# A change to a kernel

A Trainium2 kernel in raw Bass. Each change is traced through the code before it is run; then its result is given, and at the end why.

## The inputs

From the reference program:

~~~python
kernel_name = 'mk_flamingo_gated_d4_seqx_r8_a27d3c'
~~~

The reference program's inputs, by name, type and shape:

~~~text
x: float32 [32, 128, 128]
ctx_1024: float32 [32, 128, 128]
mask_BxSxS2_ff0: float32 [32, 128, 128]
mask_BxS2_ik0: int32 [32, 128]
g_xattn: float32 [4]
g_ffn: float32 [4]
L0_xattn_wq: float32 [128, 128]
L0_xattn_bq: float32 [128]
L0_xattn_wk: float32 [128, 128]
L0_xattn_bk: float32 [128]
L0_xattn_wv: float32 [128, 128]
L0_xattn_bv: float32 [128]
L0_xattn_wo: float32 [128, 128]
L0_xattn_bo: float32 [128]
L0_ffn_w1: float32 [512, 128]
L0_ffn_w2: float32 [128, 512]
L1_ffn_w_gate: float32 [512, 128]
L1_ffn_w_up: float32 [512, 128]
L1_ffn_w_down: float32 [128, 512]
L2_xattn_w_q: float32 [128, 128]
L2_xattn_w_kv: float32 [128, 16]
L2_xattn_w_concat: float32 [128, 128]
L2_ffn_switch_w: float32 [128, 8]
L2_ffn_switch_b: float32 [8]
L2_ffn_w1: float32 [8, 128, 512]
L2_ffn_b1: float32 [8, 512]
L2_ffn_w2: float32 [8, 512, 128]
L2_ffn_b2: float32 [8, 128]
L3_xattn_WQ: float32 [128, 128]
L3_xattn_WK: float32 [128, 128]
L3_xattn_WV: float32 [128, 128]
L3_xattn_WO: float32 [128, 128]
L3_ffn_W_exp: float32 [128, 512]
L3_ffn_b_exp: float32 [512]
L3_ffn_up_weights: float32 [9, 256, 2, 2]
L3_ffn_up_bias: float32 [512]
L3_ffn_down_weights: float32 [9, 256, 2, 2]
L3_ffn_W_con: float32 [512, 128]
L3_ffn_b_con: float32 [128]
L3_ffn_down_bias: float32 [128]
~~~

## The kernel

This version passes the check below. Parts that the changes do not touch are left out, as marked.

~~~python
from contextlib import ExitStack
import concourse.bass as bass
from concourse import mybir
ALU = mybir.AluOpType
ACT = mybir.ActivationFunctionType
AX = mybir.AxisListType
F32 = mybir.dt.float32
BF16 = mybir.dt.bfloat16
F16 = mybir.dt.float16
I32 = mybir.dt.int32
P = 128
NT = 32
NH, DH = 16, 8
NG, HG = 4, 4
NPART = 3
HR = 32
QT = 4
NQ = NT // QT
NP = NT // 2
HID = 512
NC = HID // P
NE = 8
NS = NT + NE
GC = 8
RW = P + 1
REGION = NT * P
ROWS = NE * REGION + NE * P
RING = 8
STAGES = 9
EPS = 1e-5
MAGIC = 1.5 * 2.0 ** 23
HALF_ZERO = 1536.0
TO_HALF = MAGIC + 0x6600
QMAX = 127.0
NEG = -1e9
SCORE_SCALE = DH ** -0.5
L1_SCALE = P ** -0.5
LOOP_FROM = 4
LAST_PHASE = "F3"
ORDER = ["L0", "F0", "L1", "F1", "L2", "F2", "L3", "F3"]
def gated_layers(nc, A, out, q_scratch, v_scratch, o_scratch, slot_in, slot_out):
    phases = ORDER[:ORDER.index(LAST_PHASE) + 1]
    ctx = ExitStack()
    with ctx:
        def sb(name, shape, dt=F32):
            return ctx.enter_context(nc.sbuf_tensor(name, shape, dt))
        def sem(name):
            return ctx.enter_context(nc.semaphore(name))
        bank_pair = [ctx.enter_context(nc.psum_tensor(f"bank{2 * i}{2 * i + 1}", [P, 2, 512], F32)) for i in range(4)]
# ... lines 50 to 57 left out
        mean = sb("mean", [P, NT])
        rstd = sb("rstd", [P, NT])
        shift = sb("shift", [P, NT])
        var_a = sb("var_a", [P, NT])
        var_b = sb("var_b", [P, NT])
# ... lines 63 to 129 left out
        VALS = 2 * QT
        VW = 32
# ... lines 132 to 152 left out
        route_m = sb("route_m", [P, 2, NT])
        ring = late[:, 0:RING * RW].rearrange("p (n d) -> p n d", d=RW)
        at = 1056
        off_max, gate_exp = (late[:, at + i * NT * NE:at + (i + 1) * NT * NE].rearrange("p (t e) -> p t e", e=NE)
# ... lines 157 to 174 left out
        slot_space = q_one[:, 1, :, :].rearrange("p i f -> p (i f)")
        slot_x = slot_space[:, 0:RING * RW].rearrange("p (n d) -> p n d", d=RW)
        slot_y = slot_space[:, 3 * HID:4 * HID].rearrange("p (n d) -> p n d", d=P)
        zeros = sb("zeros", [P, RW])
# ... lines 179 to 187 left out
        expert_rows = nc.dram_tensor("expert_rows", (ROWS, RW), F32).ap()
        token_rows = nc.dram_tensor("token_rows", (1 + NT * P + NS * P, P), F32).ap()
        s = {}
        def shared_name(name):
            phase, _, signal = name.partition("_")
            if phase in ("a", "L1", "F3") and signal in ("xn", "xt", "xe"):
                return "tile_" + signal, ("a", "L1", "F3").index(phase) * NT
            if name in ("L1_ex", "F3_ge"):
                return "tile_act", (phase == "F3") * NT
            if name in ("L1_pv", "F3_yp"):
                return "tile_out", (phase == "F3") * NT
            if name in ("L1_res", "F3_res"):
                return "tile_res", (phase == "F3") * NT
            if name in ("a_qp", "F3_hp"):
                return "tile_proj", (phase == "F3") * NT
            if phase in ("F0", "F1"):
                return "bit_" + signal, (phase == "F1" and signal != "hm") * NT
            return name, 0
        def S(name):
            name = shared_name(name)[0]
            if name not in s:
                s[name] = sem(name)
            return s[name]
        def wait(eng, name, value):
            if not isinstance(value, int) or value > 0:
                eng.wait_ge(S(name), value + shared_name(name)[1])
                if not isinstance(value, int) and eng.engine in (nc.sync.engine, nc.gpsimd.engine):
                    eng.sem_inc(S("sp_passed" if eng.engine == nc.sync.engine else "pool_passed"), 1)
        def up_to(value, most):
            return min(value, most) if isinstance(value, int) else value
        def live(u, n=NT):
            return not isinstance(u, int) or 0 <= u < n
        def each_tile(eng, body, lead=1, tail=1, n=NT, loop_from=LOOP_FROM):
            for t in range(-lead, loop_from):
                body(t, t % 2)
            loop_to = n - max(2, 2 * ((lead + 1) // 2))
            with eng.Fori(loop_from, loop_to - 1, 2) as i:
                body(i, 0)
                body(i + 1, 1)
            for t in range(loop_to, n + tail):
                body(t, t % 2)
        def tile_of(buf, t):
            return buf[:, bass.ds(t * P, P)]
        def column(buf, t):
            return buf[:, bass.ds(t, 1)]
        def over_blocks(ap, n):
            return ap.unsqueeze(1).broadcast_to([ap.shape[0], n, ap.shape[1]])
        ATT = {"L0": dict(number=0, gate=0, lag=4), "L2": dict(number=1, gate=2, lag=2),
               "L3": dict(number=2, gate=3, lag=2)}
        STATS_BEFORE = {"L0": 1, "L2": 5, "L3": 7}
        NORMS = {"L0": 1, "L2": 5, "L3": 6}
        X_LEAD = 10
        R_XN, R_XT, R_LG, R_HOT, R_RANK, R_ROW = 6, 7, 8, 11, 13, 14
        def iterations(layer):
            return range(-X_LEAD, NT + (R_ROW - QT + 1 if layer == "L2" else ATT[layer]["lag"]))
        def quad_done(t, after):
            return (t - after) // QT if (t - after) % QT == 0 and 0 <= (t - after) // QT < NQ else None
        def quad(t, lead):
            return (t + lead) // QT if (t + lead) % QT == 0 and 0 <= t + lead < NT else None
        def past(eng, name, n):
            if n > 0:
                eng.wait_ge(S(name), n)
        def bit_pairs(layer):
            return NP if layer == "F1" else 0
        def low_halves(ap):
            return ap.bitcast(F16).rearrange("p (f two) -> p two f", two=2)[:, 0, :]
        SET_IDENT, SET_VALS = 5, 9
        block = ctx.enter_context(nc.Block())
        @block.sync
        def _(sp):
            tok = "b s d -> s b d"
            for c in range(4):
                b = slice(8 * c, 8 * c + 8)
                sp.dma_start(x[:, 1024 * c:1024 * c + 1024].rearrange("p (b d) -> p b d", d=P),
                             A["x"][b].rearrange(tok)).then_inc(S("x_in"), 16)
                if c == 0:
                    sp.dma_start(l0_nat[:, 0, :], A["L0_xattn_wq"]).then_inc(S("w_l0"), 16)
                    sp.dma_start(l0_nat[:, 1, :], A["L0_xattn_wk"]).then_inc(S("w_l0"), 16)
                    sp.dma_start(l0_nat[:, 2, :], A["L0_xattn_wv"]).then_inc(S("w_l0"), 16)
                    sp.dma_start(l0_nat[:, 3, :], A["L0_xattn_wo"]).then_inc(S("w_l0"), 16)
            for c in range(4):
                b = slice(8 * c, 8 * c + 8)
                sp.dma_start(context[:, 1024 * c:1024 * c + 1024].rearrange("p (b d) -> p b d", d=P),
                             A["ctx_1024"][b].rearrange(tok)).then_inc(S("ctx_in"), 16)
            def l0_rows():
                for t in iterations("L0"):
                    u = t - 2
                    if live(u):
                        wait(sp, "t_on", u + 1)
                        sp.dma_start(o_scratch[u].rearrange("h i d -> i h d"),
                                     o_tok[:, u % 2, :].rearrange("i (h d) -> i h d", d=DH)
                                     ).then_inc(S(f"L0_oo{u % 2}"), 16)
                    u = t - 3
                    if live(u):
                        wait(sp, f"L0_oo{u % 2}", 16 * (u // 2 + 1))
# ... lines 283 to 318 left out
            if "F2" in phases:
                sp.wait_ge(S("zero_set"), 1)
                n = ROWS // P // NE
                for i in range(NE):
                    sp.dma_start(expert_rows[i * n * P:(i + 1) * n * P, :].rearrange("(r p) d -> p r d", p=P),
                                 over_blocks(zeros[:, :], n)).then_inc(S("zeroed"), 16)
            if "L2" in phases:
                sp.wait_ge(S("L1_pv"), NT)
                sp.dma_start(moe_w1.rearrange("d (e f) -> d e f", e=NE), A["L2_ffn_w1"].rearrange("e d f -> d e f")
                             ).then_inc(S("w_exp"), 16)
            if "F2" in phases:
                sp.wait_ge(S("R_slots"), 1)
                for c in range(2):
                    sp.wait_ge(S(f"scattered_{c}"), 16 * NT // 2)
                for s_no in range(NS):
                    if s_no >= RING:
                        sp.wait_ge(S(f"G_back{s_no % 4}"), 16 * ((s_no - RING) // 4 + 1))
                    past(sp, f"G_in{s_no % 2}", 16 * (s_no // 2))
                    row = sp.value_load(row_int[0:1, s_no:s_no + 1], min_val=0, max_val=ROWS - P)
                    sp.dma_start(slot_x[:, s_no % RING, :], expert_rows[bass.ds(row, P), :]
                                 ).then_inc(S(f"G_in{s_no % 2}"), 16)
                for i in range(4):
                    sp.wait_ge(S(f"G_back{i}"), 16 * NS // 4)
                for c in range(NT // GC):
                    sp.dma_start(shared[:, c * GC * P:(c + 1) * GC * P].rearrange("p (t d) -> p t d", d=P),
                                 token_rows[1 + c * GC * P:1 + (c + 1) * GC * P, :].rearrange("(t p) d -> p t d", p=P)
                                 ).then_inc(S(f"gathered_{c}"), 16)
            done = {"L0": "L0_res", "F0": "F0_res", "L1": "L1_res", "F1": "F1_res", "L2": "L2_res",
                    "F2": "B_res", "L3": "L3_res", "F3": "F3_res"}[LAST_PHASE]
            before = 0
            if LAST_PHASE in ("L0", "L2", "L3"):
                done, before = "t_res", NT * ATT[LAST_PHASE]["number"]
            def store(t, p):
                u = t - 1
                if live(u):
                    wait(sp, done, u + 1 + before)
                    sp.dma_start(out[bass.ds(u, 1)].rearrange("u s d -> (u s) d"),
                                 tile_of(x, u)).then_inc(S("stored"), 16)
            each_tile(sp, store)
            sp.wait_ge(S("stored"), 16 * NT)
        @block.gpsimd
        def _(pool):
            n_set = 0
            def const(ins):
                nonlocal n_set
                n_set += 1
                ins.then_inc(S("pool_set"), 1)
            def settle():
                pool.wait_ge(S("pool_set"), n_set)
# ... lines 368 to 401 left out
            def keep_ctxT(t, p):
                if live(t + 2):
                    wait(pool, "a_cs", t + 3)
                    pool.tensor_copy(tile_of(contextT, t + 2), oT[:, p, :]).then_inc(S("a_ctxT"), 1)
            each_tile(pool, keep_ctxT, lead=2)
            pool.wait_ge(S("bo"), 1)
# ... lines 408 to 411 left out
            def butterfly_weights(n):
                src = A["L3_ffn_up_weights"][n] if n < STAGES else A["L3_ffn_down_weights"][2 * STAGES - 1 - n]
                pool.dma_start(bf_w[:, n % 2, :],
                               src.rearrange("k i j -> (k i j)").unsqueeze(0).broadcast_to([P, 1024])
                               ).then_inc(S(f"bf_in{n % 2}"), 16)
            def butterfly(n):
# ... lines 418 to 425 left out
                    def half(buf, i):
                        return buf.rearrange("p m (n two s) -> p two m n s", two=2, s=w_n)[:, i]
                    def tmp(i):
                        return bf_t[:, i, :].rearrange("p (m n s) -> p m n s", m=m, s=w_n)
                    def wgt(c):
                        return wv[:, c].unsqueeze(1).broadcast_to([P, m, HID // 2 // w_n, w_n])
# ... lines 432 to 436 left out
                    def half(buf, i):
                        return buf.rearrange("p (n two s) -> p two n s", two=2, s=w_n)[:, i]
                    def tmp(i):
                        return bf_t[:, i, 0:HID // 2].rearrange("p (n s) -> p n s", s=w_n)
                    def wgt(c):
                        return wv[:, c]
                    a_in, b_in = half(bf_dn[:, src], 0), half(bf_dn[:, src], 1)
                    a_out, b_out = half(bf_dn[:, dst], 0), half(bf_dn[:, dst], 1)
                    order = (0, 2, 1, 3)
                for i, (c, d) in enumerate(zip(order, (a_in, b_in, a_in, b_in))):
                    last = pool.tensor_tensor(tmp(i), d, wgt(c), ALU.mult)
                    last.then_inc(S("bf_step"), 1)
                step = 6 * n + 4
                pool.wait_ge(S("bf_step"), step)
                pool.tensor_tensor(a_out, tmp(0), tmp(1), ALU.add).then_inc(S("bf_step"), 1)
                pool.tensor_tensor(b_out, tmp(2), tmp(3), ALU.add).then_inc(S("bf_step"), 1)
                step = 6 * n + 6
                pool.wait_ge(S("bf_step"), step)
                pool.sem_inc(S("bf_used"), 1)
                if n + 2 < 2 * STAGES:
                    butterfly_weights(n + 2)
            if "F3" in phases:
                pool.wait_ge(S("w_f3"), 16 * 2)
                pool.wait_ge(S("con_T"), 1)
                pool.wait_ge(S("wq_ready"), 5)
            if "F2" in phases:
                n_link = 1
                def link(ins):
                    nonlocal n_link
                    n_link += 1
                    ins.then_inc(S("pool_link"), 1)
                    pool.wait_ge(S("pool_link"), n_link)
                def norm_of_quad(c):
                    at = slice(QT * c, QT * c + QT)
                    pool.wait_ge(S("stats"), NT * 5 + QT * (c + 1))
                    link(pool.tensor_tensor(var_b[:, at], stats[:, at, 1], stats[:, at, 4], ALU.subtract))
                    link(pool.tensor_tensor(spread, var_b[:, at], var_b[:, at], ALU.mult))
                    link(pool.tensor_tensor(var_a[:, at], stats[:, at, 2], stats[:, at, 5], ALU.add))
                    link(pool.tensor_scalar(var_a[:, at], var_a[:, at], 4.0 / P, 4.0 * EPS, ALU.mult, ALU.add))
                    link(pool.tensor_tensor(var_b[:, at], var_a[:, at], spread, ALU.add))
                    link(pool.tensor_tensor(var_a[:, at], var_b[:, at], minus_half[:, :], ALU.pow))
                    link(pool.tensor_scalar(rstd[:, at], var_a[:, at], 2.0, 0.0, ALU.mult, ALU.add))
                    link(pool.tensor_tensor(twice_mean, stats[:, at, 1], stats[:, at, 4], ALU.add))
                    link(pool.tensor_scalar(twice_mean, twice_mean, -1.0, 0.0, ALU.mult, ALU.add))
                    link(pool.tensor_tensor(shift[:, at], twice_mean, var_a[:, at], ALU.mult))
                    pool.sem_inc(S("R_norm"), 1)
                def rows_of_quad(c):
                    pool.wait_ge(S("R_cnt"), c + 1)
                    first = starts_0[:, :] if c == 0 else starts[:, QT, :]
                    link(pool.tensor_copy(starts[:, 0, :], first))
                    for j in range(QT):
                        link(pool.tensor_tensor(starts[:, j + 1, :], starts[:, j, :], ranks[:, c % 2, 1, j, :], ALU.add))
                    link(pool.tensor_tensor(dest[:, c % 2, :, :], ranks[:, c % 2, 0, :, :], starts[:, 0:QT, :], ALU.add))
                    link(pool.tensor_tensor(dest[:, c % 2, :, :], dest[:, c % 2, :, :], hot[:, c % 2, :, :], ALU.mult))
                    pool.sem_inc(S("R_start"), 1)
                def scatter(c):
                    if c == 0:
                        pool.wait_ge(S("zeroed"), 16 * NE)
                    pool.wait_ge(S("R_xn"), QT * (c + 1))
                    first = c % 2 * QT
                    past(pool, f"scattered_{c % 2}", 16 * QT * (c // 2))
                    link(pool.iota(ring[:, first:first + QT, P:RW], [[P, QT], [1, 1]], base=1 + QT * P * c,
                                   channel_multiplier=1, allow_small_or_imprecise_dtypes=True))
                    pool.wait_ge(S("R_dest"), c + 1)
                    for t in range(QT * c, QT * c + QT):
                        pool.indirect_dma_start(
                            out=expert_rows, out_offset=bass.IndirectOffsetOnAxis(ap=dest_int[:, t:t + 1], axis=0),
                            in_=ring[:, t % RING, :], in_offset=None).then_inc(S(f"scattered_{c % 2}"), 16)
                for c in range(NQ + 2):
                    if c < NQ:
                        norm_of_quad(c)
                    if c >= 2:
                        rows_of_quad(c - 2)
                        scatter(c - 2)
                for s_no in range(NS):
                    pool.wait_ge(S("G_yo"), s_no + 1)
                    pool.indirect_dma_start(
                        out=token_rows, out_offset=bass.IndirectOffsetOnAxis(
                            ap=slot_row_int[:, s_no:s_no + 1], axis=0),
                        in_=slot_y[:, s_no % 4, :], in_offset=None).then_inc(S(f"G_back{s_no % 4}"), 16)
                if "F3" in phases:
                    butterfly_weights(0)
                    butterfly_weights(1)
                    for n in range(STAGES):
                        butterfly(n)
            if "F3" in phases:
                for n in range(STAGES, 2 * STAGES):
                    butterfly(n)
        @block.scalar
        def _(act):
            def row(name):
                return A[name].unsqueeze(0).broadcast_to([P, A[name].shape[0]])
            act.dma_start(gates[:, 0:4], row("g_xattn")).then_inc(S("gates_in"), 16)
            act.dma_start(gates[:, 4:8], row("g_ffn")).then_inc(S("gates_in"), 16)
            act.dma_start(bq_row[:, :], row("L0_xattn_bq")).then_inc(S("bias_in"), 16)
            act.dma_start(bv_row[:, :], row("L0_xattn_bv")).then_inc(S("bias_in"), 16)
            act.dma_start(bo_row[:, :], row("L0_xattn_bo")).then_inc(S("bias_in"), 16)
            act.dma_start(bk_row[:, :], row("L0_xattn_bk")).then_inc(S("bias_in"), 16)
            act.dma_start(quant_src[:, 0, :].rearrange("p (c d) -> p c d", d=P),
                          A["L0_ffn_w1"].rearrange("(c p) d -> p c d", p=P)).then_inc(S("w_f0"), 16)
            act.dma_start(quant_src[:, 2, :], A["L0_ffn_w2"]).then_inc(S("w_f0"), 16)
            act.dma_start(l2_wq[:, :], A["L2_xattn_w_q"]).then_inc(S("w_att"), 16)
            for i in range(2):
                act.dma_start(l2_wkv[:, i, :].rearrange("p (h d) -> p h d", d=DH),
                              A["L2_xattn_w_kv"][:, i * DH:(i + 1) * DH].unsqueeze(1).broadcast_to([P, NH, DH])
                              ).then_inc(S("w_att"), 16)
            act.dma_start(l2_wo[:, :], A["L2_xattn_w_concat"]).then_inc(S("w_att"), 16)
            act.dma_start(l3_wq[:, :], A["L3_xattn_WQ"]).then_inc(S("w_att"), 16)
            act.dma_start(l3_wkv[:, 0, :], A["L3_xattn_WK"]).then_inc(S("w_att"), 16)
            act.dma_start(l3_wkv[:, 1, :], A["L3_xattn_WV"]).then_inc(S("w_att"), 16)
            act.dma_start(l3_wo[:, :], A["L3_xattn_WO"]).then_inc(S("w_att"), 16)
            act.dma_start(switch_w[:, :], A["L2_ffn_switch_w"]).then_inc(S("w_moe"), 16)
            act.dma_start(switch_b[:, :], row("L2_ffn_switch_b")).then_inc(S("w_moe"), 16)
            act.dma_start(moe_b1n[:, :], A["L2_ffn_b1"].rearrange("e (c p) -> (e c) p", p=P)).then_inc(S("w_moe"), 16)
            act.dma_start(moe_b2_rows[:, :], A["L2_ffn_b2"].rearrange("e d -> (e d)").unsqueeze(0).broadcast_to([P, NE * P])
                          ).then_inc(S("w_moe"), 16)
            act.dma_start(con_nat[:, :, :], A["L3_ffn_W_con"].rearrange("(c p) d -> p c d", p=P)).then_inc(S("w_con"), 16)
# ... lines 554 to 561 left out
            def root(n):
                act.wait_ge(S("var"), n)
                act.activation(var_a[:, :], var_b[:, :], ACT.Sqrt).then_inc(S("std"), 1)
            root(1)
            def l0a(t, p):
                if live(t + 2):
                    wait(act, "a_xt", t + 3)
                    wait(act, "a_qp", t + 1)
                    act.activation(xnT[:, p, :], bank[p][:, 0:P], ACT.Copy).then_inc(S("a_xe"), 1)
            each_tile(act, l0a, lead=2)
            def attention(layer):
                number, own, lag = ATT[layer]["number"], layer != "L0", ATT[layer]["lag"]
                tiles, quads = number * NT, number * NQ
                own_quads = quads - NQ
                if own:
                    act.wait_ge(S("norm"), NORMS[layer])
                else:
                    act.wait_ge(S("one_head"), 1)
                def exponentials(u, g):
                    act.wait_ge(S("t_s2"), 2 * (tiles + u) + g + 1)
                    past(act, "t_pv", 2 * (tiles + u - 1) + g + 1)
                    act.activation(probs[:, 2 * g:2 * g + 2, :, :].rearrange("k g i q -> k (g i q)"),
                                   bank_pair[1][:, :, :].rearrange("k g f -> k (g f)"),
                                   ACT.Exp).then_inc(S("t_ex"), 1)
                def one_head_keys(c, i):
                    if i == 0:
                        past(act, "t_s1", 2 * (tiles + QT * (c - 1)))
                        act.wait_ge(S("t_kn"), quads + c + 1)
                    act.activation(k_one[:, c % 2, i, :], k_all[:, c % 2, :], ACT.Copy, scale=one_head[:, i:i + 1]
                                   ).then_inc(S("t_k1"), 1)
                def one_head_queries(c, i):
                    if i == 2:
                        past(act, "t_s2", 2 * (tiles + QT * (c - 1)))
                        act.wait_ge(S("t_qa"), quads + c + 1)
                    act.activation(q_one[:, c % 2, i, :], q_all[:, c % 2, :], ACT.Copy, scale=one_head[:, i:i + 1]
                                   ).then_inc(S("t_q1"), 1)
                for t in iterations(layer):
                    c = quad(t, 5)
                    if c is not None:
                        past(act, "t_s1", 2 * (tiles + QT * (c - 1)))
                        act.wait_ge(S("t_qp" if own else "t_xt"), (own_quads if own else 0) + c + 1)
                        act.activation(q_all[:, c % 2, :], bank[5], ACT.Copy, scale=SCORE_SCALE
                                       ).then_inc(S("t_qa"), 1)
                    c = quad(t, 4)
                    if own and c is not None:
                        past(act, "t_s2", 2 * (tiles + QT * (c - 1)))
                        act.wait_ge(S("t_kp"), quads + c + 1)
                        act.activation(k_all[:, c % 2, :], bank[5], ACT.Copy).then_inc(S("t_kn"), 1)
                    c = quad(t, 2)
                    if own and c is not None:
                        act.wait_ge(S("t_vp"), own_quads + c + 1)
                        past(act, "t_pv", 2 * (tiles + QT * (c - 1)))
                        act.activation(vals[:, c % 2 * QT:c % 2 * QT + QT, :, 0:DH].rearrange("k j h d -> k (j h) d"),
                                       bank[5].rearrange("k (f d) -> k f d", d=DH), ACT.Copy).then_inc(S("t_ve"), 1)
                    u = t - lag
                    if live(u):
                        act.wait_ge(S("t_ot"), tiles + u + 1)
                        past(act, "t_yp", tiles + u - 1)
                        act.activation(oT[:, u % 2, :], bank[7][:, 0:P], ACT.Copy).then_inc(S("t_oe"), 1)
                    if live(t):
                        exponentials(t, 0)
                    u = t - 1
                    if live(u):
                        act.wait_ge(S("t_pv"), 2 * (tiles + u) + 2)
                        past(act, "t_ut", tiles + u - 1)
                        act.activation(o_heads[:, u % 2, :], bank[4][:, 0:2 * P], ACT.Copy).then_inc(S("t_ue"), 1)
                    w = t - R_XT
                    if layer == "L2" and live(w):
                        act.wait_ge(S("R_xt"), w + 1)
                        past(act, "R_lp", w - 1)
                        act.activation(xnT[:, w % 2, :], bank[7][:, 2 * P:3 * P], ACT.Copy).then_inc(S("R_xe"), 1)
                    w = t - R_XN
                    if layer == "L2" and live(w):
                        c = w // QT
                        act.wait_ge(S("R_norm"), c + 1)
                        past(act, f"scattered_{c % 2}", 16 * QT * (c // 2))
                        act.activation(ring[:, w % RING, 0:P], tile_of(x, w), ACT.Identity, bias=shift[:, w:w + 1],
                                       scale=rstd[:, w:w + 1]).then_inc(S("R_xn"), 1)
                    u = t + X_LEAD
                    if own and live(u):
                        past(act, "t_xt", quads + u // QT)
                        act.activation(xn_quad[:, u % QT, :], x[:, u * P:(u + 1) * P], ACT.Identity,
                                       bias=shift[:, u:u + 1], scale=rstd[:, u:u + 1]).then_inc(S("t_xn"), 1)
                    c = quad(t, 6)
                    if own and c is not None:
                        act.wait_ge(S("t_xt"), quads + c + 1)
                        past(act, "t_qp", own_quads + c)
                        act.activation(xnT_quad[:, :], bank[5], ACT.Copy).then_inc(S("t_xe"), 1)
                    if quad(t, 4) is not None:
                        one_head_keys(quad(t, 4), 0)
                        one_head_keys(quad(t, 4), 1)
                    if quad(t, 3) is not None:
                        one_head_keys(quad(t, 3), 2)
                        one_head_keys(quad(t, 3), 3)
                    if quad(t, 2) is not None:
                        one_head_queries(quad(t, 2), 2)
                    if quad(t, 1) is not None:
                        one_head_queries(quad(t, 1), 3)
                    if live(t):
                        exponentials(t, 1)
            attention("L0")
            def bit_ffn(layer, gated):
                pairs = bit_pairs(layer)
                act.wait_ge(S("norm"), 4 if gated else 2)
                for j in range(-5, NP):
                    u = j + 3
                    if live(u, NP):
                        for r in range(2):
                            act.wait_ge(S("bit_hp"), 2 * (pairs + u) + r + 1)
                            if gated:
                                past(act, "bit_hm", 2 * (u - 1) + r + 1)
                                g = act.activation(bit_gate[:, r, :], bank[2 * r], ACT.Silu,
                                                   scale=small[:, u % 2, 12 + r:13 + r])
                            else:
                                past(act, "bit_ht", pairs + u - 1)
                                g = act.activation(bit_hid[:, 2 * (u % 2) + r, :], bank[2 * (u % 2) + r], ACT.Gelu,
                                                   scale=small[:, u % 2, 12 + r:13 + r])
                            g.then_inc(S("bit_ge"), 1)
                    u = j + 5
                    if live(u, NP):
                        past(act, "bit_qx", pairs + u - 1)
                        for n in (2 * u, 2 * u + 1):
                            m = act.activation(xn_quad[:, n % 4, :], tile_of(x, n), ACT.Identity,
                                               bias=shift[:, n:n + 1], scale=rstd[:, n:n + 1])
                        m.then_inc(S("bit_xn"), 1)
                    u = j + 4
                    if live(u, NP):
                        act.wait_ge(S("bit_xt"), pairs + u + 1)
                        past(act, "bit_hp", 2 * (pairs + u - 1))
                        act.activation(xqT_bf[:, u % 2, :], bank[6].bitcast(F16)[:, 0:2 * P], ACT.Copy,
                                       bias=-HALF_ZERO).then_inc(S("bit_xe"), 1)
                    v = j + 2
                    if live(v, NP):
                        act.wait_ge(S("bit_ht"), pairs + v + 1)
                        past(act, "bit_yp", pairs + v - 1)
                        act.activation(bit_hidT[:, v % 2, :], bank[4 + v % 2].bitcast(F16)[:, 0:2 * HID], ACT.Copy,
                                       bias=-HALF_ZERO).then_inc(S("bit_he"), 1)
            if "F0" in phases:
                root(2)
                bit_ffn("F0", False)
            if "L1" in phases:
                root(3)
                def l1(t, p):
# ... lines 705 to 708 left out
                    if live(t + 1):
# ... lines 710 to 712 left out
                        act.activation(hid2[:, 1 - p, 0:P], hid[:, 1 - p, 0:P], ACT.Exp,
                                       bias=small[:, 1 - p, 0:1],
                                       accum_out=small[:, 1 - p, 1:2]).then_inc(S("L1_ex"), 1)
                    if live(t):
# ... lines 717 to 720 left out
            if "F1" in phases:
                root(4)
                bit_ffn("F1", True)
            if "L2" in phases:
                root(5)
                attention("L2")
            if "F2" in phases:
                act.wait_ge(S("R_hot"), NQ)
                act.activation(gate_exp, off_max, ACT.Exp).then_inc(S("R_exp"), 1)
                act.wait_ge(S("R_b1"), 1)
                act.wait_ge(S("R_slots"), 1)
                for t in range(-2, NS):
# ... lines 733 to 736 left out
                    if live(t, NS):
# ... lines 738 to 740 left out
                        for c in range(NC):
                            m = act.activation(hid2[:, t % 2, c * P:(c + 1) * P], bank[2 + t % 2][:, c * P:(c + 1) * P],
                                               ACT.Gelu_apprx_tanh, bias=moe_b1[:, bass.ds(e * NC + c, 1)])
                        m.then_inc(S("G_ge"), 1)
            if "L3" in phases:
                root(6)
                attention("L3")
            if "F3" in phases:
                root(7)
                act.wait_ge(S("f3_bias"), 1)
                def f3(t, p):
                    if live(t + 2):
                        wait(act, "F3_xt", t + 3)
                        wait(act, "F3_hp", t + 1)
                        act.activation(xnT[:, p, :], bank[4 + p][:, 0:P], ACT.Copy).then_inc(S("F3_xe"), 1)
                    if live(t + 1):
                        wait(act, "F3_hp", t + 2)
                        wait(act, "F3_yp", t)
                        for c in range(NC):
                            g = act.activation(hid[:, 1 - p, c * P:(c + 1) * P], bank[1 - p][:, c * P:(c + 1) * P],
                                               ACT.Gelu, bias=up_bias[:, c:c + 1])
                        g.then_inc(S("F3_ge"), 1)
                each_tile(act, f3, lead=2)
        @block.tensor
        def _(pe):
# ... lines 766 to 795 left out
            def attention(layer):
                number, own = ATT[layer]["number"], layer != "L0"
                lag, masked = ATT[layer]["lag"], layer == "L3"
                tiles, quads = number * NT, number * NQ
                own_tiles, own_quads = tiles - NT, quads - NQ
                pe.wait_ge(S("pool_set"), SET_VALS)
                pe.wait_ge(S("fut"), 8)
# ... lines 803 to 810 left out
                wq, wk, wv, wo = {
                    "L0": (None, l0_T[:, 1, :], None, l0_T[:, 3, :]),
                    "L2": (l2_wq[:, :], l2_wkv[:, 0, :], l2_wkv[:, 1, :], l2_wo[:, :]),
                    "L3": (l3_wq[:, :], l3_wkv[:, 0, :], l3_wkv[:, 1, :], l3_wo[:, :])}[layer]
                def group(buf, u, g):
                    at = slice(u % QT * P, u % QT * P + P)
                    rows = slice(HR * g, HR * g + HR)
                    return buf[rows, u // QT % 2, at] if len(buf.shape) == 3 else buf[rows, u // QT % 2, :, at]
# ... lines 819 to 851 left out
                def weighted_values(u, g):
# ... lines 853 to 860 left out
                    for s in range(2):
                        for j in range(HG):
                            first = VW * (2 * HG * g + 2 * j + s) - VW // 2 * s
                            m = pe.matmul(bank[4][32 * j:32 * j + 32, g * P:(g + 1) * P], v[:, first:first + VW],
                                          probs[:, 2 * g + j // 2, j % 2 * 2 + s, :], start=(g == 0 and s == 0), stop=(g == 1 and s == 1))
                    m.then_inc(S("t_pv"), 1)
                for t in iterations(layer):
                    u = t - lag
                    if layer == "L2":
                        past(pe, "t_oe", tiles + min(u, NT))
                        w = t - R_LG
                        if live(w):
                            pe.wait_ge(S("R_xe"), w + 1)
                            past(pe, "R_cnt", (t - R_RANK + QT - 1) // QT)
                            pe.matmul(bank[7][:, P:P + NE], xnT[:, w % 2, :], switch_w[:, :], start=True, stop=True
                                      ).then_inc(S("R_lp"), 1)
                        c = quad_done(t, R_RANK)
                        if c is not None:
                            pe.wait_ge(S("R_hot"), c + 1)
                            pe.wait_ge(S("R_lg"), min(t - R_LG, NT))
                            for n, counted in enumerate((earlier, ones_bf)):
                                m = pe.matmul(bank[7][:, P + (n + 1) * QT * NE:P + (n + 2) * QT * NE], counted[:, :],
# ... lines 883 to 902 left out
                    if live(u):
# ... lines 904 to 908 left out
                        pe.matmul(y, oT[:, u % 2, :], wo, start=True, stop=True).then_inc(S("t_yp"), 1)
                    w = t - R_XT
                    if layer == "L2" and live(w):
                        pe.wait_ge(S("R_xn"), w + 1)
                        pe.wait_ge(S("t_oe"), tiles + min(u + 1, NT))
                        past(pe, "R_lg", t - R_LG + 1)
                        past(pe, "R_cnt", (t - R_RANK) // QT + 1)
                        pe.transpose(bank[7][:, 2 * P:3 * P], ring[:, w % RING, 0:P], ident[:, :]).then_inc(S("R_xt"), 1)
                    c = quad(t, 6)
                    if c is not None:
# ... lines 919 to 928 left out
                    if c is not None:
# ... lines 930 to 933 left out
                        else:
                            for j in range(QT):
                                m = pe.matmul(bank[5][:, j * P:(j + 1) * P], tile_of(contextT, QT * c + j), wk,
                                              start=True, stop=True)
                            m.then_inc(S("t_kp"), 1)
# ... lines 939 to 950 left out
                    c = quad(t, 6)
                    if own and c is not None:
                        pe.wait_ge(S("t_xe"), own_quads + c + 1)
                        pe.matmul(bank[5], wq, xnT_quad[:, :], start=True, stop=True).then_inc(S("t_qp"), 1)
                    c = quad(t, 3)
                    if own and c is not None:
                        pe.wait_ge(S("t_kn"), quads + c + 1)
                        for j in range(QT):
                            m = pe.matmul(bank[5][:, j * P:(j + 1) * P], tile_of(contextT, QT * c + j), wv,
                                          start=True, stop=True)
                        m.then_inc(S("t_vp"), 1)
            attention("L0")
            def bit_ffn(layer, gated):
                for i in (0, 1, 2):
                    if i == 1 and not gated:
                        continue
                    n = {("F0", 0): 1, ("F0", 2): 2, ("F1", 0): 3, ("F1", 1): 4, ("F1", 2): 5}[layer, i]
# ... lines 968 to 1022 left out
            if "L1" in phases:
                def l1(t, p):
# ... lines 1025 to 1028 left out
                    if live(t + 2):
                        wait(pe, "L1_xe", t + 3)
                        wait(pe, "L1_sm", t + 1)
                        pe.matmul(bank[2 + p][:, 0:P], xnT[:, p, :], tile_of(contextT, t + 2), start=True,
                                  stop=True).then_inc(S("L1_sp"), 1)
                    if live(t):
# ... lines 1035 to 1037 left out
                    if live(t - 1):
                        wait(pe, "L1_te", t)
                        wait(pe, "L1_res", t - 2)
                        pe.matmul(bank[7 - p][:, 0:P], oT[:, 1 - p, :], tile_of(context, t - 1), start=True,
                                  stop=True).then_inc(S("L1_pv"), 1)
                each_tile(pe, l1, lead=3)
            if "F1" in phases:
# ... lines 1045 to 1047 left out
                bit_ffn("F1", True)
            if "L2" in phases:
                attention("L2")
            if "F2" in phases:
                w2 = moe_w2[:, :, :, :].rearrange("f e c d -> f (e c d)")
                expert = {}
                def load_expert(t):
                    if live(t, NS):
                        expert[t] = pe.value_load(expert_int[0:1, t:t + 1], min_val=0, max_val=NE - 1)
# ... lines 1057 to 1059 left out
                for t in range(-2, NS + 1):
                    if live(t + 2, NS):
                        pe.wait_ge(S(f"G_in{t % 2}"), 16 * ((t + 2) // 2 + 1))
                        past(pe, "G_xe", t + 1)
                        pe.transpose(bank[(4, 7)[t % 2]][:, 0:P], slot_x[:, (t + 2) % RING, 0:P], ident[:, :]
                                     ).then_inc(S("G_xt"), 1)
                    if live(t + 1, NS):
# ... lines 1067 to 1124 left out
        def _(dve):
            n_link = 0
            def link(ins):
                nonlocal n_link
                n_link += 1
                ins.then_inc(S("dve_link"), 1)
                dve.wait_ge(S("dve_link"), n_link)
            n_step = 0
            def step(ins):
                nonlocal n_step
                n_step += 1
                ins.then_inc(S("bit_step"), 1)
                return n_step
            def tile_stats(u):
                if isinstance(u, int):
                    dve.bn_stats(stats[:, u, :], x[:, u * P:(u + 1) * P]).then_inc(S("stats"), 1)
                    return
                dve.bn_stats(stats[:, bass.ds(u, 1), :].rearrange("p u s -> p (u s)"), tile_of(x, u)
                             ).then_inc(S("stats"), 1)
            def norm_stats(n, n_stats=None, scale_by_keep=False):
# ... lines 1145 to 1151 left out
                link(dve.tensor_scalar(var_b[:, :], var_b[:, :], EPS, None, ALU.add))
                dve.sem_inc(S("var"), 1)
                link(dve.tensor_tensor(mean[:, :], stats[:, :, 1], stats[:, :, 4], ALU.add))
                link(dve.tensor_scalar(mean[:, :], mean[:, :], 0.5, None, ALU.mult))
                dve.wait_ge(S("std"), n)
                link(dve.reciprocal(rstd[:, :], var_a[:, :]))
                if scale_by_keep:
                    link(dve.tensor_tensor(rstd[:, :], rstd[:, :], keep[:, :], ALU.mult))
                link(dve.scalar_tensor_tensor(out=shift[:, :], in0=mean[:, :], scalar=-1.0, in1=rstd[:, :],
                                              op0=ALU.mult, op1=ALU.mult))
                dve.sem_inc(S("norm"), 1)
            def normed(dst, u, name):
                dve.tensor_scalar(dst, tile_of(x, u), column(mean, u), column(rstd, u), ALU.subtract,
                                  ALU.mult).then_inc(S(name), 1)
            dve.wait_ge(S("pool_set"), 2)
# ... lines 1167 to 1173 left out
            link(dve.tensor_reduce(max_row[:, :], head_of[:, :].rearrange("p (i g) -> p i g", i=HG), AX.X, ALU.add))
            dve.sem_inc(S("one_head"), 1)
            dve.wait_ge(S("wT"), 1)
            link(dve.tensor_copy(l0_T[:, :, :].rearrange("i n o -> i (n o)"), bank[7][:, :]))
# ... lines 1178 to 1187 left out
            link(dve.tensor_scalar(keep[:, :], bank[5][:, P:P + NT], 0.0, None, ALU.is_equal))
            dve.sem_inc(S("wT_out"), 1)
            dve.wait_ge(S("bias_in"), 64)
            dve.wait_ge(S("tgate"), 1)
            dve.tensor_scalar(bo_row[:, :], bo_row[:, :], tgate[:, 0:1], None, ALU.mult).then_inc(S("bo"), 1)
            dve.wait_ge(S("ctx_in"), 64)
            def l0a(t, p):
                if live(t + 3):
                    wait(dve, "a_xt", t + 2)
                    dve.tensor_copy(ctx_one[:, 1 - p, :], tile_of(context, t + 3)).then_inc(S("a_cc"), 1)
                    wait(dve, "a_cc", t + 4)
                    normed(xn[:, 1 - p, :], t + 3, "a_xn")
                if live(t):
                    wait(dve, "a_qp", t + 1)
                    for stage, half, bias in ((stage_q, 0, bq_row), (stage_v, 1, bv_row)):
                        dve.tensor_tensor(stage[:, bass.ds(t, 1), :].rearrange("p u d -> p (u d)"),
                                          bank[2 + p][:, half * P:(half + 1) * P], bias[:, :],
                                          ALU.add).then_inc(S("a_qv"), 1)
                if live(t + 2):
# ... lines 1207 to 1211 left out
            def attention(layer):
                number, own = ATT[layer]["number"], layer != "L0"
                lag, gate = ATT[layer]["lag"], ATT[layer]["gate"]
                tiles, quads = number * NT, number * NQ
                def maxima(u, g):
                    order = 1 - g
                    dve.wait_ge(S("t_s1"), 2 * (tiles + u) + order + 1)
                    dve.tensor_reduce(nmax[:, u % 2, 0, :].rearrange("q (g i) -> q g i", i=HG)[:, 2 * g:2 * g + 2, :],
                                      bank_pair[0][:, :, :].rearrange("q g (i k) -> q g i k", i=HG), AX.X, ALU.max,
                                      negate=True).then_inc(S("t_mx"), 1)
                def one_head_queries(c, i):
                    if i == 0:
                        past(dve, "t_s2", 2 * (tiles + QT * (c - 1)))
                        dve.wait_ge(S("t_qa"), quads + c + 1)
                    dve.tensor_scalar(q_one[:, c % 2, i, :], q_all[:, c % 2, :], one_head[:, i:i + 1], None, ALU.mult
                                      ).then_inc(S("t_q1_dve"), 1)
# ... lines 1228 to 1232 left out
                    def by_group(ap):
                        return ap.rearrange("q (g i) -> q g i", i=HG)
# ... lines 1235 to 1243 left out
                for t in iterations(layer):
                    c = quad(t, 4)
                    if not own and c is not None:
                        past(dve, "t_s2", 2 * (tiles + QT * (c - 1)))
                        dve.wait_ge(S("t_kp"), quads + c + 1)
# ... lines 1249 to 1251 left out
                    if live(t + 1):
                        dve.wait_ge(S("t_mt"), tiles + t + 2)
                        past(dve, "t_s2", 2 * (tiles + t))
                        dve.tensor_tensor(nmax_one[:, (t + 1) % 2, :, :], over_blocks(bank[6][:, 3 * P:4 * P].bitcast(BF16)[:, 0:P], HG),
                                          max_row[:, :].unsqueeze(2).broadcast_to([P, HG, P]), ALU.mult
                                          ).then_inc(S("t_nm"), 1)
                    w = t - R_LG
                    if layer == "L2" and live(w):
                        dve.wait_ge(S("R_lp"), w + 1)
                        dve.wait_ge(S("t_oe"), tiles + min(t - lag + 1, NT))
                        past(dve, "R_rank", (t - R_RANK) // QT + 1)
                        dve.tensor_tensor(logits[:, w // QT % 2, w % QT, :], bank[7][:, P:P + NE], switch_b[:, :], ALU.add
                                          ).then_inc(S("R_lg"), 1)
# ... lines 1265 to 1313 left out
            def hot_experts(c):
                own, of_quad = logits[:, c % 2, :, :], off_max[:, QT * c:QT * c + QT, :]
                most = quad_m.unsqueeze(2).broadcast_to([P, QT, NE])
                numbers = over_blocks(expert_no[:, :], QT)
                dve.wait_ge(S("R_lg"), QT * (c + 1))
                link(dve.tensor_reduce(quad_m, own, AX.X, ALU.max))
                link(dve.tensor_tensor(of_quad, own, most, ALU.subtract))
                link(dve.tensor_scalar(route_a, of_quad, 0.0, float(NE), ALU.is_lt, ALU.mult))
                link(dve.tensor_tensor(route_a, route_a, numbers, ALU.add))
                link(dve.tensor_reduce(quad_m, route_a, AX.X, ALU.min))
                past(dve, "R_start", c - 1)
                dve.tensor_tensor(hot[:, c % 2, :, :], numbers, most, ALU.is_equal).then_inc(S("R_hot"), 1)
# ... lines 1326 to 1460 left out
            if "F2" in phases:
                dve.wait_ge(S("R_start"), NQ)
                link(dve.tensor_scalar(fill[:, 0, :], starts[:, QT, :], 1.0 / P, (P - 1) / P - 0.498, ALU.mult, ALU.add))
                link(dve.tensor_scalar(fill[:, 0, :], fill[:, 0, :], MAGIC, None, ALU.add))
# ... lines 1465 to 1533 left out
                def f3(t, p):
                    if live(t + 3):
                        wait(dve, "F3_xt", t + 2)
                        normed(xn[:, 1 - p, :], t + 3, "F3_xn")
                    if live(t):
                        dve.tensor_tensor(tile_of(x, t), tile_of(x, t), con_bias[:, 0, :],
                                          ALU.add).then_inc(S("F3_b"), 1)
                        wait(dve, "F3_b", t + 1)
                        wait(dve, "F3_yp", t + 1)
                        dve.scalar_tensor_tensor(out=tile_of(x, t), in0=bank[2 + p][:, 0:P],
                                                 scalar=tgate[:, 7:8], in1=tile_of(x, t), op0=ALU.mult,
                                                 op1=ALU.add).then_inc(S("F3_res"), 1)
                each_tile(dve, f3, lead=3)
def kernel(**inputs):
# ... lines 1548 to 1553 left out
    for name, a in inputs.items():
        a = _np.ascontiguousarray(a)
        arrays[f"in_{name}_dram"] = a
        args[name] = nc.dram_tensor(f"in_{name}_dram", a.shape, _mybir.dt.from_np(a.dtype), kind="ExternalInput").ap()
    out = nc.dram_tensor("out_0_dram", (NT, P, P), F32, kind="ExternalOutput").ap()
    slots = [nc.dram_tensor(f"slot_{n}", (NS * P, P), F32).ap() for n in ("in", "out")]
    scratch = [nc.dram_tensor(f"{n}_scratch", (NT, NH, P, DH), F32).ap() for n in "qvo"]
# ... lines 1561 to 1564 left out
~~~

## The check

Each version is built for the chip and then run in the instruction-level simulator with its race detector on. The run must end, and the outputs must be finite and agree with the reference within bounds. A version can fail by a data race, a semaphore race, a deadlock, NaN or inf, wrong values, a read of memory that it has not written, or a refusal by the build. The simulator fills memory that was never written with NaN and refuses most reads of bytes that still belong to an earlier tile. The race detector takes semaphore waits and drains, with what follows from them, as order. Queue order serves between TensorE's matmuls and transposes, except in the row-tile case below; on another engine it does not order a compute instruction's write after an earlier compute instruction's read, whatever the distance. It also counts as data races, when nothing orders them, two engines on one PSUM bank and 32-partition quadrant, reads included; two matmuls from different row tiles of one tiling mode into one bank and quadrant; and two Pool instructions in which different Q7 cores both read or both write the same 16 partitions, the cores being counted from each operand's start partition. A wait on an engine's compute instruction covers its earlier compute instructions. Most reads of SBUF or PSUM bytes last written under another tensor's name are refused, padding included.

## Change 1, to the kernel above

~~~diff
--- before.py
+++ after.py
@@ -237,7 +237,7 @@
         STATS_BEFORE = {"L0": 1, "L2": 5, "L3": 7}
         NORMS = {"L0": 1, "L2": 5, "L3": 6}
         X_LEAD = 10
-        R_XN, R_XT, R_LG, R_HOT, R_RANK, R_ROW = 6, 7, 8, 11, 13, 14
+        R_XT, R_LG, R_HOT, R_RANK, R_ROW = 7, 8, 11, 13, 14
         def iterations(layer):
             return range(-X_LEAD, NT + (R_ROW - QT + 1 if layer == "L2" else ATT[layer]["lag"]))
         def quad_done(t, after):
@@ -479,7 +479,10 @@
                     link(pool.tensor_tensor(twice_mean, stats[:, at, 1], stats[:, at, 4], ALU.add))
                     link(pool.tensor_scalar(twice_mean, twice_mean, -1.0, 0.0, ALU.mult, ALU.add))
                     link(pool.tensor_tensor(shift[:, at], twice_mean, var_a[:, at], ALU.mult))
-                    pool.sem_inc(S("R_norm"), 1)
+                    past(pool, f"scattered_{c % 2}", 16 * QT * (c // 2))
+                    for w in range(QT * c, QT * c + QT):
+                        pool.tensor_scalar(ring[:, w % RING, 0:P], tile_of(x, w), rstd[:, w:w + 1], shift[:, w:w + 1],
+                                           ALU.mult, ALU.add).then_inc(S("R_xn"), 1)
                 def rows_of_quad(c):
                     pool.wait_ge(S("R_cnt"), c + 1)
                     first = starts_0[:, :] if c == 0 else starts[:, QT, :]
@@ -492,7 +495,6 @@
                 def scatter(c):
                     if c == 0:
                         pool.wait_ge(S("zeroed"), 16 * NE)
-                    pool.wait_ge(S("R_xn"), QT * (c + 1))
                     first = c % 2 * QT
                     past(pool, f"scattered_{c % 2}", 16 * QT * (c // 2))
                     link(pool.iota(ring[:, first:first + QT, P:RW], [[P, QT], [1, 1]], base=1 + QT * P * c,
@@ -630,13 +632,6 @@
                         act.wait_ge(S("R_xt"), w + 1)
                         past(act, "R_lp", w - 1)
                         act.activation(xnT[:, w % 2, :], bank[7][:, 2 * P:3 * P], ACT.Copy).then_inc(S("R_xe"), 1)
-                    w = t - R_XN
-                    if layer == "L2" and live(w):
-                        c = w // QT
-                        act.wait_ge(S("R_norm"), c + 1)
-                        past(act, f"scattered_{c % 2}", 16 * QT * (c // 2))
-                        act.activation(ring[:, w % RING, 0:P], tile_of(x, w), ACT.Identity, bias=shift[:, w:w + 1],
-                                       scale=rstd[:, w:w + 1]).then_inc(S("R_xn"), 1)
                     u = t + X_LEAD
                     if own and live(u):
                         past(act, "t_xt", quads + u // QT)
~~~

### Trace

1. The diff, hunk by hunk.
   - The constant `R_XN` (6) is dropped; `R_XT, R_LG, R_HOT, R_RANK, R_ROW` keep 7, 8, 11, 13, 14.
   - In `norm_of_quad(c)` on Pool, the `R_norm` increment goes. In its place come a `past` on `scattered_{c % 2}` and four `pool.tensor_scalar` writes into `ring[:, w % RING, 0:P]`, each incrementing `R_xn`. They read `x`, `rstd` and `shift`.
   - In `scatter(c)` on Pool, the wait `R_xn >= QT * (c + 1)` goes.
   - In `attention` on ScalarE, the L2 block that waited on `R_norm` and `scattered`, wrote `ring` and incremented `R_xn` goes.

2. Names and counts. The printed users of `R_XN` were the removed block alone, and the only printed waiter on `R_norm` was there too. `R_xn` was incremented once per tile by ScalarE, 32 in all; now Pool does it once per tile, 8 quads of 4, also 32. TensorE still waits `R_xn >= w + 1` before `pe.transpose(bank[7][:, 2 * P:3 * P], ring[:, w % RING, 0:P], ...)`. The count agrees and the tile order 0 to 31 is kept. Parts of `attention` are left out, so no unseen user can be excluded.

3. Legality of the new instruction. Its output is [128,128] F32 in SBUF, its input is a tile of `x` in SBUF, and its scalars are [128,1] F32 columns, both of one dtype. No PSUM is touched, so the rule that Pool has no PSUM access is kept. The arithmetic is x*rstd + shift, the same as Identity with scale `rstd` and bias `shift`. Every operand starts at partition 0, so each Q7 core stays on its own 16 partitions.

4. Are `rstd` and `shift` finished before they are read? `rstd` is written through `link(...)`, which waits on `pool_link` for that instruction, and `shift` is the last linked write before the new loop. Both waits stand before the first `tensor_scalar`. The values of `x` are covered by `pool.wait_ge(S("stats"), NT * 5 + QT * (c + 1))`: for c = 0 that is 164, and `bn_stats` reads the tile that the L2 residual has produced. The residual lines of `attention` are left out, but the existing quad statistics rest on the same count. This reading is ordered.

5. The wait removed from `scatter`: can the indirect DMA read `ring` columns 0:P before the `tensor_scalar` lands? The DMA is issued after `link(pool.iota(...))`, whose completion is awaited by `pool_link`. A wait on an engine's compute instruction covers its earlier compute instructions under the check, and the four `tensor_scalar` instructions of that quad come earlier on Pool. That closes the question. The iota writes column P only, so it shares no bytes with them.

6. The new wait must be placed in Pool's order. The driver is
   `for c in range(NQ + 2):` with `if c < NQ: norm_of_quad(c)` and `if c >= 2: rows_of_quad(c - 2); scatter(c - 2)`.
   With NQ = 8, c runs 0 to 9.
   - c = 0: `past(pool, "scattered_0", 16 * 4 * 0)` has n = 0 and emits no wait. Ring slots 0 to 3 are written and `R_xn` climbs to 4. No scatter is issued.
   - c = 1: `past(pool, "scattered_1", 0)` emits no wait. Slots 4 to 7 are written and `R_xn` climbs to 8. No scatter is issued.
   - c = 2: `norm_of_quad(2)` runs first. After `shift` it emits `wait_ge(scattered_0, 16 * 4 * 1) = 64`.

7. Who raises `scattered_0` to 64? The printed increments are those of `indirect_dma_start(...).then_inc(S(f"scattered_{c % 2}"), 16)` inside `scatter`. `scatter(0)` issues four of them, for tiles 0 to 3, each adding 16, giving exactly 64. SyncE's later wait is `16 * NT // 2 = 256`, which is 16 tiles of 16 for the even quads, so the count leaves no room for another incrementer. `scatter(0)` is called from the same trip c = 2, after `norm_of_quad(2)` and `rows_of_quad(0)`. Thus the Pool stream holds the wait for 64 in front of the only instructions that can supply it.

8. Could Pool pass the wait and issue the DMA anyway? The Trainium skill's architecture page gives each engine its own instruction stream and program counter, and the GPSIMD queue is described as strict FIFO; a semaphore wait on that stream holds what follows it. The indirect DMAs come from Pool itself, with no other issuer. `scattered_0` stays at 0, so the wait can never be met.

9. Why the old code escaped this. The `past` on `scattered` stood on ScalarE, another queue, so Pool could raise `R_norm` to 3, go on to `rows_of_quad(0)` and `scatter(0)`, and release ScalarE. The move put the slot-reuse wait in front of its own producer: the ring holds 8 tiles, or two quads, while the driver runs the norm two quads ahead of the scatter.

10. The spread of the stall. `R_xn` stops at 8, so TensorE's transpose with w = 8 waits for 9 and never starts. ScalarE's `R_xt >= 9` follows. SyncE waits for `scattered_0` at 256. Nothing outside Pool can break the cycle.

11. Something earlier than the stall? The first two trips write `ring` slots 0 to 7 in `late`, whose earlier uses are in lines left out. Pool starts them only after 164 statistics, hence after the first L2 residuals, which follow F1. Quads 0 and 1 reuse no slot, so no write there overtakes a transpose or a scatter of the same ring. The printed lines show no race, and nothing unwritten is read.

12. Weighing. The self-wait at c = 2 is met on every schedule, because it is fixed by program order on one queue. Races on slot reuse from quad 2 onward cannot be reached. The forecast is a hang: Pool waits for `scattered_0 >= 64` ahead of `scatter(0)`.

Verdict before the run: it deadlocks (chance of passing: 2 in 100).

### Result

The version deadlocked.

~~~text
DeadlockException: Deadlock detected!
simulate(): machine quiescent with 22 timeline(s) still parked — deadlock:
  core 0 I-10614: parked on SemWait { wait: SyncWait { sync_type: semaphore, id: 230, ant_name: Some("t_nm"), wait_mode: sem_ge_imm, wait_value: Some(49), wait_reg: None }, receive_overhead_ns: 29 }
  core 0 I-1130: parked on SemWait { wait: SyncWait { sync_type: semaphore, id: 129, ant_name: Some("scattered_0"), wait_mode: sem_ge_imm, wait_value: Some(64), wait_reg: None }, receive_overhead_ns: 35 }
  core 0 I-19485: parked on SemWait { wait: SyncWait { sync_type: semaphore, id: 157, ant_name: Some("R_start"), wait_mode: sem_ge_imm, wait_value: Some(1), wait_reg: None }, receive_overhead_ns: 7 }
[cut]
~~~

## Trying a fix

Steps 6 to 8 found this. I-1130, parked on `scattered_0` at 64, is Pool's wait in `norm_of_quad(2)`, ahead of `scatter(0)`. I-19485, parked on `R_start` at 1, lacks `rows_of_quad(0)` behind it. Only the ring write must follow `scatter(c - 2)`; `t_nm` at 49 is likely a consequence.

~~~diff
--- before.py
+++ after.py
@@ -480,4 +480,5 @@
                     link(pool.tensor_scalar(twice_mean, twice_mean, -1.0, 0.0, ALU.mult, ALU.add))
                     link(pool.tensor_tensor(shift[:, at], twice_mean, var_a[:, at], ALU.mult))
+                def ring_of_quad(c):
                     past(pool, f"scattered_{c % 2}", 16 * QT * (c // 2))
                     for w in range(QT * c, QT * c + QT):
@@ -511,4 +512,6 @@
                         rows_of_quad(c - 2)
                         scatter(c - 2)
+                    if c < NQ:
+                        ring_of_quad(c)
                 for s_no in range(NS):
                     pool.wait_ge(S("G_yo"), s_no + 1)
~~~

Pool now issues `scatter(c - 2)` before it waits for those DMAs and refills their slots. Quads 0 and 1 need no wait, so `R_xn` reaches 8; quad 2 is first needed by the transpose at t = 15, after quad 0's rows are due at `R_ROW` 14. `R_cnt` orders the old transposes before reuse. All 32 increments remain. Left-out users of `R_norm` or of `late`, and a routing tie, are the remaining risks, judged small. Chance of passing: 87 in 100.

The patched version passed the check.

The run bears out the cause. The patch cures the fault: Pool issues `scatter(c - 2)` before the slot-reuse wait, and every moved write stays on Pool. That order gives up no part of the change, since those DMAs must end before reuse. The forecast's remarks on `R_cnt` and on rows due at 14 lean on left-out lines. A pass does not show those orders one by one, and the patched version was not run on a chip.

## Why change 1 failed

The deciding rule comes from the code: a wait stood ahead of its only producer on one in-order stream. The architecture page of the Trainium skill gives each engine a single instruction stream synchronised by semaphores, so a chip would hang too (not run).

The trace in hindsight. The forecast was right; steps 6 and 7 decided it, and they hold.

Step 10 is wrong about SyncE: `sp.wait_ge(S("R_slots"), 1)` stands ahead of its waits for 256. The line that raises `R_slots` is left out, but it likely comes after DVE's F2 wait for `R_start` at `NQ`, so SyncE most likely parks on `R_slots`. Step 10 also leaves out the waiter on `R_start`, most likely DVE. Its account of TensorE is doubtful: DVE raises `t_nm`, TensorE is the likely waiter for it at 49, and so TensorE may be parked there and not at the transpose's wait for 9; the lines that would settle it are left out.

Steps 2, 3, 4 and 11 rested partly on left-out lines, those of `attention` and those of the buffers `x` and `late`. The patched version keeps the moved writes and the removal of `R_norm`, so those doubts close under the check.

To carry over. When work that waits for a buffer slot to be released moves onto the engine that also issues the releasing work, run the loop by hand to the first reuse and check that the release is issued before the wait in that engine's own program order.
